# A change to a kernel

A Trainium2 kernel in raw Bass. Each change is traced through the code before it is run; then its result is given, and at the end why.

## The inputs

From the reference program:

~~~python
kernel_name = 'mk_gnn_ffn_d1_gnn_r8_61ea5e'
~~~

The reference program's inputs, by name, type and shape:

~~~text
x: float32 [12500, 256]
src: int32 [200000]
dst: int32 [200000]
L0_gnn_W_s: float32 [256, 256]
L0_gnn_W_t: float32 [256, 256]
L0_gnn_W_attn: float32 [1, 256]
L0_gnn_W_fc: float32 [256, 256]
L0_gnn_b_fc: float32 [256]
L0_ffn_router_w1: float32 [256, 128]
L0_ffn_router_b1: float32 [128]
L0_ffn_router_w2: float32 [128, 6]
L0_ffn_router_b2: float32 [6]
L0_ffn_expert_w1: float32 [6, 256, 256]
L0_ffn_expert_b1: float32 [6, 256]
L0_ffn_expert_w2: float32 [6, 256, 256]
L0_ffn_expert_b2: float32 [6, 256]
L0_ffn_expert_w3: float32 [6, 256, 256]
L0_ffn_expert_b3: float32 [6, 256]
~~~

## The kernel

This version passes the check below. Parts that the changes do not touch are left out, as marked.

~~~python
from contextlib import ExitStack
import concourse.bass as bass
from concourse import mybir
F32, I32 = mybir.dt.float32, mybir.dt.int32
ALU, ACT, AX = mybir.AluOpType, mybir.ActivationFunctionType, mybir.AxisListType
P = 128
D = 256
KD = D // P
EXPERTS = 6
SLOTS = 18
WIN = P * SLOTS
SUBS = 3
# ... lines 13 to 16 left out
SPAN_SLOTS = PARTS * TILES
SPAN = PARTS * STRETCH
# ... lines 19 to 25 left out
def gat_moe(nc, a, out):
# ... lines 27 to 45 left out
    def tile(name, shape, dt=F32, on=root):
        return on.enter_context(nc.sbuf_tensor(name, shape, dt))
    def bank(name, on, shape=(P, 512)):
        return on.enter_context(nc.psum_tensor(name, list(shape), F32))
    def sem(name, on):
        return on.enter_context(nc.semaphore(name))
    ticks = root.enter_context(nc.semaphore("ticks"))
    def hold(engine, semaphore, value):
        engine.wait_ge(semaphore, value)
        engine.sem_inc(ticks, 1)
    def load_window(engine, start, tiles, loaded):
        for to, of in tiles:
            engine.dma_start(to, of[bass.ds(start, WIN)].rearrange("(p k) -> p k", k=SLOTS)).then_inc(loaded, 16)
    with root:
# ... lines 60 to 100 left out
        late_weights = sem("late_weights", root)
        per_row = n_edges // edge_rows
        pieces = per_row // PIECE
        with ExitStack() as s:
# ... lines 105 to 127 left out
            begins_in, begin_ok, width_ok = (sem(n, s) for n in ("begins_in", "begin_ok", "width_ok"))
            attn_in, counted, zeroed, base_ok, sign_ok = (sem(n, s) for n in ("attn_in", "counted", "zeroed", "base_ok", "sign_ok"))
            dst_in, last_ok, below_ok, count_ok, piece_ok = (sem(n, s) for n in ("dst_in", "last_ok", "below_ok", "count_ok", "piece_ok"))
            row_in, first_ok, inside_ok, start_ok, stored = (sem(n, s) for n in ("row_in", "first_ok", "inside_ok", "start_ok", "stored"))
            with nc.Block() as block:
# ... lines 133 to 176 left out
                def _(dve):
# ... lines 178 to 186 left out
                    dve.tensor_tensor(below[:, :, :], last_f[:, :].unsqueeze(1).to_broadcast([edge_rows, blocks, pieces]),
                                      block_base[0:edge_rows, :].unsqueeze(2).to_broadcast([edge_rows, blocks, pieces]),
                                      ALU.is_lt).then_inc(below_ok, 1)
# ... lines 190 to 200 left out
                    dve.tensor_scalar(w_sign[:, 0:D], w_attn[:, :], 0.0, 2 * (1 - NEG_SLOPE), ALU.is_ge, ALU.mult).then_inc(sign_ok, 1)
                    dve.scalar_tensor_tensor(w_abs[:, :], w_attn[:, :], -1.0, w_attn[:, :], ALU.mult, ALU.max).then_inc(sign_ok, 1)
                    for part in range(2):
                        for k in range(KD):
                            dve.scalar_tensor_tensor(unused[:, k, part, :], w_st[:, k, part, 0:D], 1.0, w_attn[:, :], ALU.mult, ALU.mult,
                                                     accum_out=w_st[:, k, part, D:D + 1]).then_inc(sign_ok, 1)
                    dve.wait_ge(sign_ok, 2 + 2 * KD)
                    dve.tensor_scalar(w_st[:, :, :, D + 1:FW], w_st[:, :, :, D:D + 1], -1.0, None, ALU.mult).then_inc(sign_ok, 1)
                    for part in range(2):
                        w_part = w_st[:, :, part, 0:D]
                        dve.tensor_tensor(w_part, w_part, w_abs[:, :].unsqueeze(1).to_broadcast([P, KD, D]), ALU.mult).then_inc(sign_ok, 1)
# ... lines 212 to 218 left out
                    dve.tensor_scalar(inside[:, :], piece_row[:, :], first_node[:, :], None, ALU.is_lt).then_inc(inside_ok, 1)
# ... lines 220 to 222 left out
                    dve.scalar_tensor_tensor(start_f[:, :], piece_f[:, :], float(PIECE), inside_sum[:, :],
                                             ALU.mult, ALU.add).then_inc(start_ok, 1)
                    dve.wait_ge(start_ok, 1)
                    dve.tensor_copy(start_i[:, :], start_f[:, :]).then_inc(start_ok, 1)
                    dve.tensor_scalar(edge_at[:, blocks:blocks + 1], ones[0:1, 0:1], float(n_edges), None, ALU.mult)
# ... lines 228 to 230 left out
                    dve.tensor_tensor(width[:, :], edge_at[:, 1:blocks + 1], edge_at[:, 0:blocks], ALU.subtract).then_inc(width_ok, 1)
# ... lines 232 to 237 left out
        with ExitStack() as s:
# ... lines 239 to 248 left out
            x_loaded = [sem(f"x_loaded{l}", s) for l in range(lanes)]
            proj_stored = [sem(f"proj_stored{l}", s) for l in range(lanes)]
            stats_ok, moments_ok, var_ok, std_ok, rstd_ok, f_ok, turned_ok, ft_ok, product_ok, proj_ok = (
                sem("p_" + n, s) for n in ("stats", "moments", "var", "std", "rstd", "f", "turned", "ft", "product", "proj"))
# ... lines 253 to 256 left out
            with nc.Block() as block:
# ... lines 258 to 274 left out
                def _(dve):
                    def step(r, first):
# ... lines 277 to 280 left out
                        hold(dve, stats_ok, r + 1)
# ... lines 282 to 289 left out
                        for l in range(lanes):
                            if not first:
                                dve.wait_ge(turned_ok, (r - 1) * lanes + l + 1)
                            dve.tensor_scalar(f[l][:, :], x_in[l][:, :], moments[:, l, 0:1], rstd[:, l, :],
                                              ALU.subtract, ALU.mult).then_inc(f_ok, 1)
# ... lines 295 to 310 left out
                        if not first or l >= product_banks:
                            pe.wait_ge(proj_ok, n + 1 - bank_free(l, product_banks))
                        for k in range(KD):
                            for part in range(2):
                                last = pe.matmul(product[l % product_banks][part][:, 0:FW], f_t[l][:, k, :], w_st[:, k, part, :],
                                                 start=k == 0, stop=k == KD - 1)
                        last.then_inc(product_ok, 1)
                    def step(r, first):
                        turn(r, 0, first)
                        for l in range(1, lanes):
                            turn(r, l, first)
                            project(r, l - 1, first)
                        project(r, lanes - 1, first)
                    step(0, True)
                    with pe.Fori(1, rounds) as r:
                        step(r, False)
                @block.scalar
                def _(act):
                    def copy_turned(r, l, first):
                        act.wait_ge(turned_ok, r * lanes + l + 1)
                        if not first:
                            act.wait_ge(proj_stored[l], 48 * r)
                        act.activation(f_t[l][:, :, :], turned[l % turn_banks][:, 0:D].rearrange("p (k n) -> p k n", k=KD), ACT.Copy).then_inc(ft_ok, 1)
                    def copy_product(r, l):
                        act.wait_ge(product_ok, r * lanes + l + 1)
                        for part in range(2):
                            last = act.activation(proj[l][:, part, :], product[l % product_banks][part][:, 0:FW], ACT.Copy)
                        last.then_inc(proj_ok, 1)
                        act.wait_ge(proj_ok, r * lanes + l + 1)
                        act.dma_start(rows_of(ps_table, r, l), proj[l][:, 0, :]).then_inc(proj_stored[l], 16)
                    def root(r):
                        act.wait_ge(var_ok, r + 1)
                        act.activation(std[:, :, :], std[:, :, :], ACT.Sqrt).then_inc(std_ok, 1)
                    def step(r, first, more):
                        copy_turned(r, 0, first)
                        for l in range(1, lanes):
                            copy_turned(r, l, first)
                            copy_product(r, l - 1)
                            if more and l == ROOT_AT:
                                root(r + 1)
                        copy_product(r, lanes - 1)
                    root(0)
                    step(0, True, True)
                    with act.Fori(1, rounds - 1) as r:
                        step(r, False, True)
                    step(rounds - 1, False, False)
                    for l in range(lanes):
                        act.wait_ge(proj_stored[l], 48 * rounds)
        node_terms = tile("node_terms", [P, blocks, 2])
        ring, z_ring = 12, 6
        HOT_FROM, HOT_SLOTS = 4, 3
        OPEN_AT, PART_AT = 14, (16, 20)
        SCORE_AT, HI_AT, LO_AT = 1, 2, (4, 7, 10)
        steps = spans // 2
        STEP_SLOTS = 2 * SPAN_SLOTS
        FEATS = 3
        FEAT_AT = (8, 22, 36)
        FIRST_AT = SPAN_SLOTS + 5
        assert (PAIRS - HOT_FROM) * HOT_SLOTS == SPAN_SLOTS and STEP_SLOTS % ring == 0 and STEP_SLOTS % z_ring == 0
        assert FEATS * (steps - 1) < blocks <= FEATS * steps
        with ExitStack() as s:
            idx = [tile(f"sc_idx{h}", [P, SPAN_SLOTS], I32, s) for h in range(2)]
            dst_cols = [tile(f"sc_dst{h}", [P, SPAN_SLOTS], I32, s) for h in range(2)]
            dst_row = [tile(f"sc_dst_row{h}", [P, SPAN], I32, s) for h in range(2)]
            pt_block = [tile(f"pt_block{h}", [P, PARTS, FW], F32, s) for h in range(2)]
            ft_block = [tile(f"ft_block{j}", [P, KD, P], F32, s) for j in range(FEATS)]
            feat_block = [tile(f"feat_block{j}", [P, D], F32, s) for j in range(FEATS)]
            one_hot = [tile(f"one_hot{h}", [P, SPAN], F32, s) for h in range(2)]
            local = [tile(f"local{h}", [P, SPAN_SLOTS], F32, s) for h in range(2)]
            at_least = [tile(f"at_least{h}", [P, SPAN_SLOTS], F32, s) for h in range(2)]
            gap = [tile(f"sc_gap{h}", [P, SPAN_SLOTS], F32, s) for h in range(2)]
            src_part = [tile(f"src_part{h}", [P, 2, SPAN_SLOTS], I32, s) for h in range(2)]
            weight = [tile(f"weight{h}", [P, SPAN_SLOTS], F32, s) for h in range(2)]
            lo_hot = [tile(f"lo_hot{h}", [P, SPAN_SLOTS, P], F32, s) for h in range(2)]
            hi_hot = [tile(f"hi_hot{h}", [P, SPAN_SLOTS, blocks], F32, s) for h in range(2)]
            z = [tile(f"z{r}", [P, FW], F32, s) for r in range(ring)]
            first_most = tile("first_most", [P, 1], F32, s)
            first_row = tile("first_row", [1, 1], F32, s)
            taken_off = tile("taken_off", [P, 1], F32, s)
            pt_rows = [bank(f"pt_rows{r}", s) for r in range(z_ring)]
# ... lines 391 to 399 stand in the diff
                sem("sc_" + n, s) for n in ("less", "weighed", "block", "block_kept", "e_stored"))
            ft_loaded = [sem(f"sc_ft_loaded{j}", s) for j in range(FEATS)]
            feat_stored = [sem(f"sc_feat_stored{j}", s) for j in range(FEATS)]
            first_ok, first_turned = (sem("sc_" + n, s) for n in ("first", "first_turned"))
            def span_of(table, b):
                return table[bass.ds(b * SPAN, SPAN)].rearrange("(j p k) -> p j k", j=PARTS, k=TILES)
            def by_part(t):
                return t[:, :].rearrange("p (j k) -> p j k", j=PARTS)
            def feats(g):
                return range(FEATS) if not isinstance(g, int) or g < steps - 1 else range(blocks - FEATS * (steps - 1))
            with nc.Block() as block:
                @block.sync
                def _(sp):
                    def load_features(g, j, first):
                        if not first:
                            hold(sp, block_ok, FEATS * (g - 1) + j + 1)
                        sp.dma_start(ft_block[j][:, :, :], ft_table[bass.ds((FEATS * g + j) * P, P), :]).then_inc(ft_loaded[j], 16)
                    def store_scores(b):
                        hold(sp, score_ok, b + 1)
                        sp.dma_start(span_of(e_flat, b), e_all[:, bass.ds(b * SPAN_SLOTS, SPAN_SLOTS)].rearrange("p (j k) -> p j k", j=PARTS)).then_inc(e_stored, 16)
                    def step(g, first):
                        for h in range(2):
                            b = 2 * g + h
                            at = [sp.value_load(bases[0:1, bass.ds(PARTS * b + j, 1)], min_val=0, max_val=nodes - P) for j in range(PARTS)]
# ... lines 424 to 430 stand in the diff
                            sp.dma_start(dst_row[h][:, :], a["dst"][bass.ds(b * SPAN, SPAN)].partition_broadcast(P)).then_inc(loaded[h], 16)
                            for j in feats(g):
                                if (j > 0) == (h > 0):
                                    load_features(g, j, first)
                            if not first:
                                store_scores(b - 2)
                    step(0, True)
                    for to, of in late_loads:
                        sp.dma_start(to, of).then_inc(late_weights, 16)
                    with sp.Fori(1, steps - 1) as g:
                        step(g, False)
                    step(steps - 1, False)
                    for h in range(2):
                        store_scores(spans - 2 + h)
                    sp.wait_ge(e_stored, 16 * spans)
                @block.gpsimd
                def _(gp):
                    def step(g, first):
# ... lines 449 to 455 stand in the diff
                            gp.indirect_dma_start(z[r][:, :], None, ps_table,
                                                  bass.IndirectOffsetOnAxis(ap=idx[h][:, k:k + 1], axis=0),
                                                  compute_op=ALU.add).then_inc(gathered[r // 2], 16)
                    step(0, True)
                    with gp.Fori(1, steps) as g:
                        step(g, False)
                @block.tensor
                def _(pe):
                    def add_exps(b, h, slots):
                        if slots[0] == 0:
                            pe.wait_ge(lo_hot_ok, 3 * (b + 1))
                            pe.wait_ge(weighed_ok, b + 1)
                        for k in slots:
                            ends = isinstance(b, int)
                            last = pe.matmul(node_sums[:, 0:blocks], lo_hot[h][:, k, :], hi_hot[h][:, k, :],
                                             start=ends and b == 0 and k == 0, stop=ends and b == spans - 1 and k == SPAN_SLOTS - 1,
                                             skip_group_check=True)
                        if slots[-1] == SPAN_SLOTS - 1:
                            last.then_inc(added, 1)
                    def block_features(g, j, first):
                        pe.wait_ge(ft_loaded[j], 16 * (g + 1))
                        if not (first and j == 0):
                            pe.wait_ge(block_kept, FEATS * g + j)
                        for k in range(KD):
                            last = pe.matmul(block_bank[:, 0:D], ft_block[j][:, k, :], w_fc[:, k, :], start=k == 0, stop=k == KD - 1)
                        last.then_inc(block_ok, 1)
                    def first_maximum():
                        pe.wait_ge(first_ok, 1)
                        pe.wait_ge(block_kept, 2)
                        pe.transpose(block_bank[0:1, 0:P], first_most[:, :], ident[:, :]).then_inc(first_turned, 1)
                        pe.wait_ge(first_ok, 2)
                        pe.matmul(block_bank[:, P:P + 1], ones[0:1, :], first_row[:, :], start=True, stop=True).then_inc(first_turned, 1)
                    def step(g, first):
                        for q in range(STEP_SLOTS):
# ... lines 490 to 496 stand in the diff
                                pe.wait_ge(z_ok, n - z_ring + 1)
                            pe.matmul(pt_rows[r][:, 0:FW], one_hot[h][:, part * STRETCH + k:(part + 1) * STRETCH:TILES],
                                      pt_block[h][:, part, :], start=True, stop=True).then_inc(pt_ok, 1)
                            if first and q == FIRST_AT:
                                first_maximum()
                            if q in FEAT_AT and FEAT_AT.index(q) in feats(g):
                                if first and q > FIRST_AT:
                                    pe.wait_ge(taken_ok, 1)
                                block_features(g, FEAT_AT.index(q), first)
                            pair = q % SPAN_SLOTS // 2
                            if not first and q % 2 and pair >= HOT_FROM:
                                at = (pair - HOT_FROM) * HOT_SLOTS
                                add_exps(2 * g + h - 2, h, range(at, at + HOT_SLOTS))
                    step(0, True)
                    step(1, False)
                    with pe.Fori(2, steps - 1) as g:
                        step(g, False)
                    step(steps - 1, False)
                    for h in range(2):
                        add_exps(spans - 2 + h, h, range(SPAN_SLOTS))
                @block.scalar
                def _(act):
                    def exps(b, h):
                        act.wait_ge(less_ok, b + 1)
                        act.activation(weight[h][:, :], weight[h][:, :], ACT.Exp).then_inc(exp_ok, 1)
                    def weigh_rows(b, h, slots):
                        if slots[0] == 0:
                            act.wait_ge(exp_ok, b + 1)
                            act.wait_ge(hi_hot_ok, b + 1)
                        for k in slots:
                            last = act.activation(hi_hot[h][:, k, :], hi_hot[h][:, k, :], ACT.Copy, scale=weight[h][:, k:k + 1])
                        if slots[-1] == SPAN_SLOTS - 1:
                            last.then_inc(weighed_ok, 1)
                    def keep_features(g, j, first):
                        m = FEATS * g + j
                        act.wait_ge(block_ok, m + 1)
                        if not first:
                            act.wait_ge(feat_stored[j], 16 * g)
                        act.activation(feat_block[j][:, :], block_bank[:, 0:D], ACT.Copy).then_inc(block_kept, 1)
                        act.wait_ge(block_kept, m + 1)
                        act.dma_start(feat[bass.ds(m * P, P), 0:D], feat_block[j][:, :]).then_inc(feat_stored[j], 16)
                    def step(g, first):
                        for q in range(STEP_SLOTS):
                            h, r, n = q // SPAN_SLOTS, q % ring, STEP_SLOTS * g + q
                            if q - 1 in FEAT_AT and FEAT_AT.index(q - 1) in feats(g):
                                keep_features(g, FEAT_AT.index(q - 1), first)
                            act.wait_ge(pt_ok, n + 1)
                            if not first or q >= ring:
                                act.wait_ge(dot_ok, n - ring + 1)
                            act.activation(z[r][:, :], pt_rows[q % z_ring][:, 0:FW], ACT.Copy).then_inc(z_ok, 1)
                            if not (first and h == 0):
                                b = 2 * g + h - 1
                                if q % SPAN_SLOTS == 6:
                                    exps(b, 1 - h)
                                pair = q % SPAN_SLOTS // 2
                                if q % 2 and pair >= HOT_FROM:
                                    at = (pair - HOT_FROM) * HOT_SLOTS
                                    weigh_rows(b, 1 - h, range(at, at + HOT_SLOTS))
                    step(0, True)
                    with act.Fori(1, steps - 1) as g:
                        step(g, False)
                    step(steps - 1, False)
                    for j in range(FEATS):
                        act.wait_ge(feat_stored[j], 16 * (steps if j in feats(steps - 1) else steps - 1))
                    exps(spans - 1, 1)
                    weigh_rows(spans - 1, 1, range(SPAN_SLOTS))
                @block.vector
                def _(dve):
                    def dot(g, q, r):
                        if q % 2 == 0:
                            dve.wait_ge(gathered[r // 2], 32 * (STEP_SLOTS // ring * g + q // ring + 1))
                        dve.scalar_tensor_tensor(z[r][:, :], z[r][:, :], 0.0, w_sign[:, :],
# ... lines 569 to 590 stand in the diff
                        some = slice(part * STRETCH, (part + 1) * STRETCH)
                        dve.tensor_tensor(one_hot[h][:, some], dst_row[h][:, some],
                                          node_of[:, bass.ds(PARTS * (2 * g + h) + part, 1)].to_broadcast([P, STRETCH]),
                                          ALU.is_equal).then_inc(one_hot_ok, 1)
                    def score(b, h):
                        some = bass.ds(b * SPAN_SLOTS, SPAN_SLOTS)
                        dve.wait_ge(dot_ok, SPAN_SLOTS * (b + 1))
                        dve.tensor_tensor(e_all[:, some], e_all[:, some], valid_all[:, some], ALU.mult).then_inc(kept_ok, 1)
                        dve.wait_ge(kept_ok, b + 1)
                        dve.tensor_tensor(e_all[:, some], e_all[:, some], gap[h][:, :], ALU.add).then_inc(score_ok, 1)
                    def hi_rows(b, h, first):
                        dve.wait_ge(part_ok, 2 * b + 2)
                        if not first:
                            dve.wait_ge(added, b - 1)
                        dve.tensor_tensor(hi_hot[h][:, :, :], src_part[h][:, 0, :].unsqueeze(2).to_broadcast([P, SPAN_SLOTS, blocks]),
                                          iota[:, 0:blocks].unsqueeze(1).to_broadcast([P, SPAN_SLOTS, blocks]),
                                          ALU.is_equal).then_inc(hi_hot_ok, 1)
                    def less(b, h):
                        dve.wait_ge(taken_ok, 1)
                        dve.wait_ge(score_ok, b + 1)
                        dve.scalar_tensor_tensor(weight[h][:, :], e_all[:, bass.ds(b * SPAN_SLOTS, SPAN_SLOTS)], taken_off[:, :],
                                                 limits[:, 1:2].to_broadcast([P, SPAN_SLOTS]), ALU.subtract, ALU.min).then_inc(less_ok, 1)
                    def lo_rows(h, third):
                        some = slice(third * SPAN_SLOTS // 3, (third + 1) * SPAN_SLOTS // 3)
                        dve.tensor_tensor(lo_hot[h][:, some, :], src_part[h][:, 1, some].unsqueeze(2).to_broadcast([P, SPAN_SLOTS // 3, P]),
                                          iota[:, :].unsqueeze(1).to_broadcast([P, SPAN_SLOTS // 3, P]), ALU.is_equal).then_inc(lo_hot_ok, 1)
                    def first_maximum():
                        dve.wait_ge(score_ok, 1)
                        dve.tensor_reduce(first_most[:, :], e_all[:, 0:SPAN_SLOTS], AX.X, ALU.max).then_inc(first_ok, 1)
                        dve.wait_ge(first_turned, 1)
                        dve.tensor_reduce(first_row[:, :], block_bank[0:1, 0:P], AX.X, ALU.max).then_inc(first_ok, 1)
                        dve.wait_ge(first_turned, 2)
                        dve.tensor_copy(taken_off[:, :], block_bank[:, P:P + 1]).then_inc(taken_ok, 1)
                    def step(g, first, more=True):
                        for q in range(STEP_SLOTS):
                            h, k, b = q // SPAN_SLOTS, q % SPAN_SLOTS, 2 * g + q // SPAN_SLOTS - 1
                            if more or h == 0:
                                if k == OPEN_AT:
                                    open_span(g + h, 1 - h, first and h == 0)
                                if k in PART_AT:
                                    one_hot_part(g + h, 1 - h, PART_AT.index(k))
                            dot(g, q, q % ring)
                            if first and h == 0:
                                continue
                            if k == SCORE_AT:
                                score(b, 1 - h)
                                if first:
                                    first_maximum()
                            if k == HI_AT:
                                hi_rows(b, 1 - h, first or (isinstance(g, int) and g == 1 and h == 0))
                                less(b, 1 - h)
                            if k in LO_AT:
                                lo_rows(1 - h, LO_AT.index(k))
                    open_span(0, 0, True)
                    for part in range(PARTS):
                        one_hot_part(0, 0, part)
                    step(0, True)
                    step(1, False)
                    with dve.Fori(2, steps - 1) as g:
                        step(g, False)
                    step(steps - 1, False, False)
                    score(spans - 1, 1)
                    hi_rows(spans - 1, 1, False)
                    less(spans - 1, 1)
                    for third in range(3):
                        lo_rows(1, third)
            masked = lo_hot[0][:, :, :].rearrange("p k n -> p (k n)")[:, 0:cols]
            gaps = hi_hot[0][:, :, :].rearrange("p k n -> p (k n)")[:, 0:cols]
            extreme = at_least[0]
            turned_sb = tile("turned_sb", [1, 2], F32, s)
            verdict = tile("verdict", [P, 8], F32, s)
            rescale = tile("rescale", [P, 2], F32, s)
            total = tile("total", [P, blocks], F32, s)
            step_ok, found_ok, turned_ok, row_ok, spread_ok, off_ok, scale_ok, terms_ok, stored = (
                sem("j_" + n, s) for n in ("step", "found", "turned", "row", "spread", "off", "scale", "terms", "stored"))
            with nc.Block() as block:
                @block.vector
                def _(dve):
                    dve.tensor_tensor(masked, e_all[:, :], valid_all[:, :], ALU.mult).then_inc(step_ok, 1)
                    dve.tensor_scalar(gaps, valid_all[:, :], BIG, -BIG, ALU.mult, ALU.add).then_inc(step_ok, 1)
# ... lines 671 to 673 left out
                    dve.tensor_tensor(masked, gaps, masked, ALU.subtract).then_inc(step_ok, 1)
# ... lines 675 to 682 left out
                    dve.tensor_tensor(rescale[:, 0:1], taken_off[:, :], shift[:, 0:1], ALU.subtract).then_inc(off_ok, 1)
# ... lines 684 to 686 left out
                    dve.tensor_scalar(verdict[:, 2:3], rescale[:, 0:1], -RANGE_MAX, None, ALU.is_ge).then_inc(step_ok, 1)
                    dve.wait_ge(step_ok, 7)
                    dve.scalar_tensor_tensor(verdict[:, 3:4], verdict[:, 0:1], RANGE_MAX, verdict[:, 1:2],
                                             ALU.is_le, ALU.mult).then_inc(step_ok, 1)
                    dve.wait_ge(step_ok, 8)
                    dve.tensor_tensor(verdict[:, 4:5], verdict[:, 3:4], verdict[:, 2:3], ALU.mult).then_inc(step_ok, 1)
                    dve.wait_ge(step_ok, 9)
                    dve.scalar_tensor_tensor(fits[0:1, :], widest[:, :], float(WIN), verdict[0:1, 4:5], ALU.is_le, ALU.mult)
                    dve.wait_ge(scale_ok, 1)
                    dve.tensor_scalar(total[:, :], node_sums[:, 0:blocks], rescale[:, 1:2], 1e-37, ALU.mult, ALU.max).then_inc(step_ok, 1)
# ... lines 697 to 718 left out
        with ExitStack() as s:
            idx = tile("any_idx", [P, SLOTS], I32, s)
# ... lines 721 to 726 left out
            loaded, clamped, gathered, sum_ok, dot_ok, end_ok, stored = (
                sem("any_" + n, s) for n in ("loaded", "clamped", "gathered", "sum", "dot", "end", "stored"))
            with nc.Block() as block:
                @block.sync
                def _(sp):
                    fit = sp.value_load(fits[0:1, 0:1], min_val=0, max_val=1)
                    with sp.If(fit == 0):
                        with sp.Fori(0, all_windows) as w:
                            hold(sp, dot_ok, SLOTS * (w + 1))
                            load_window(sp, w * WIN, ((idx[:, :], a["src"]), (dst_cols[:, :], a["dst"])), loaded)
# ... lines 737 to 741 left out
                def _(gp):
                    fit = gp.value_load(fits[0:1, 0:1], min_val=0, max_val=1)
                    with gp.If(fit == 0):
                        with gp.Fori(0, all_windows) as w:
                            hold(gp, loaded, 32 * (w + 1))
                            hold(gp, clamped, w + 2)
                            for k in range(SLOTS):
                                hold(gp, dot_ok, SLOTS * (w + 1) + k)
                                gp.indirect_dma_start(ps_row[:, :], None, ps_table,
                                                      bass.IndirectOffsetOnAxis(ap=idx[:, k:k + 1], axis=0)).then_inc(gathered, 16)
# ... lines 752 to 754 left out
                def _(dve):
                    fit = dve.value_load(fits[0:1, 0:1], min_val=0, max_val=1)
                    with dve.If(fit == 0):
                        dve.sem_inc(clamped, 1)
                        dve.sem_inc(sum_ok, SLOTS)
                        dve.sem_inc(dot_ok, SLOTS)
                        with dve.Fori(0, all_windows) as w:
                            dve.wait_ge(loaded, 32 * (w + 1))
                            dve.tensor_scalar(valid_all[:, bass.ds(w * SLOTS, SLOTS)], dst_cols[:, :], float(nodes), None, ALU.is_lt)
                            dve.tensor_scalar(dst_idx[:, :], dst_cols[:, :], float(nodes - 1), None, ALU.min).then_inc(clamped, 1)
                            for k in range(SLOTS):
                                dve.wait_ge(gathered, 32 * (SLOTS * w + k + 1))
                                dve.wait_ge(dot_ok, SLOTS * (w + 1) + k)
                                dve.tensor_tensor(z[:, :], ps_row[:, :], pt_row[:, :], ALU.add).then_inc(sum_ok, 1)
                                dve.wait_ge(sum_ok, SLOTS * (w + 1) + k + 1)
                                dve.scalar_tensor_tensor(z[:, :], z[:, :], 0.0, w_sign[:, :], ALU.max, ALU.mult,
                                                         accum_out=e_all[:, bass.ds(w * SLOTS + k, 1)]).then_inc(dot_ok, 1)
# ... lines 772 to 774 left out
                        dve.tensor_scalar(gap[:, whole], valid_all[:, whole], BIG, -BIG, ALU.mult, ALU.add).then_inc(end_ok, 1)
                        dve.tensor_tensor(e_all[:, whole], e_all[:, whole], valid_all[:, whole], ALU.mult).then_inc(end_ok, 1)
                        dve.wait_ge(end_ok, 3)
                        dve.tensor_tensor(e_all[:, whole], e_all[:, whole], gap[:, whole], ALU.add).then_inc(end_ok, 1)
        with ExitStack() as s:
# ... lines 780 to 786 left out
            loaded, went, exp_in, exp_out, stored = (sem("node_" + n, s) for n in ("loaded", "went", "exp_in", "exp_out", "stored"))
            MAX_STEPS, SUM_STEPS, OPEN_STEPS, CLOSE_STEPS = 6, 5, 2, 3
            BLOCK_STEPS = OPEN_STEPS + all_windows * (MAX_STEPS + SUM_STEPS) + CLOSE_STEPS
            with nc.Block() as block:
                @block.sync
                def _(sp):
                    fit = sp.value_load(fits[0:1, 0:1], min_val=0, max_val=1)
                    with sp.If(fit == 0):
                        def load(w):
                            sp.dma_start(src_row[:, :], a["src"][bass.ds(w * WIN, WIN)].partition_broadcast(P)).then_inc(loaded, 16)
                            sp.dma_start(e_row[:, :], e_flat[bass.ds(w * WIN, WIN)].partition_broadcast(P)).then_inc(loaded, 16)
                        with sp.Fori(0, blocks) as b:
                            with sp.Fori(0, all_windows) as w:
                                hold(sp, went, b * BLOCK_STEPS + OPEN_STEPS + w * MAX_STEPS)
                                load(w)
                            with sp.Fori(0, all_windows) as w:
                                hold(sp, went, b * BLOCK_STEPS + OPEN_STEPS + all_windows * MAX_STEPS + w * SUM_STEPS)
# ... lines 804 to 816 left out
                def _(dve):
                    fit = dve.value_load(fits[0:1, 0:1], min_val=0, max_val=1)
                    with dve.If(fit == 0):
                        with dve.Fori(0, blocks) as b:
                            base = b * BLOCK_STEPS
                            dve.tensor_scalar(most[:, :], ones[:, 0:1], -BIG, None, ALU.mult).then_inc(went, 1)
                            dve.tensor_scalar(total[:, :], ones[:, 0:1], 0.0, None, ALU.mult).then_inc(went, 1)
                            with dve.Fori(0, all_windows) as w:
                                at = base + OPEN_STEPS + w * MAX_STEPS
                                hold(dve, went, at)
                                dve.wait_ge(loaded, 32 * (b * (2 * all_windows) + w + 1))
                                dve.tensor_scalar(mine[:, :], src_row[:, :], node_id[:, bass.ds(b, 1)], None, ALU.is_equal).then_inc(went, 1)
                                dve.wait_ge(went, at + 1)
                                dve.tensor_scalar(gap[:, :], mine[:, :], BIG, -BIG, ALU.mult, ALU.add).then_inc(went, 1)
                                dve.tensor_tensor(e_row[:, :], e_row[:, :], mine[:, :], ALU.mult).then_inc(went, 1)
# ... lines 832 to 837 left out
                            with dve.Fori(0, all_windows) as w:
                                at = base + OPEN_STEPS + all_windows * MAX_STEPS + w * SUM_STEPS
                                hold(dve, went, at)
                                dve.wait_ge(loaded, 32 * (b * (2 * all_windows) + all_windows + w + 1))
                                dve.tensor_scalar(mine[:, :], src_row[:, :], node_id[:, bass.ds(b, 1)], None, ALU.is_equal).then_inc(went, 1)
                                dve.tensor_scalar(e_row[:, :], e_row[:, :], most[:, :], 0.0, ALU.subtract, ALU.min).then_inc(exp_in, 1)
                                dve.wait_ge(exp_out, b * all_windows + w + 1)
                                dve.wait_ge(went, at + 1)
                                dve.tensor_tensor(e_row[:, :], e_row[:, :], mine[:, :], ALU.mult).then_inc(went, 1)
# ... lines 847 to 856 left out
                            hold(dve, went, close + 3)
        with ExitStack() as s:
            idx = [tile(f"mx_idx{h}", [P, SLOTS], I32, s) for h in range(2)]
            dst_cols = [tile(f"mx_dst{h}", [P, SLOTS], I32, s) for h in range(2)]
            e_cols = [tile(f"mx_e{h}", [P, SLOTS], F32, s) for h in range(2)]
            local = [tile(f"mx_local{h}", [P, SLOTS], F32, s) for h in range(2)]
# ... lines 863 to 892 left out
            loaded = [sem(f"mx_loaded{h}", s) for h in range(2)]
            gathered = [sem(f"mx_gathered{h}", s) for h in range(2)]
            local_ok, diff_ok, min_ok, exp_ok, alpha_ok, hot_ok, used = (
                [sem(f"mx_{n}{h}", s) for h in range(2)] for n in ("local", "diff", "min", "exp", "alpha", "hot", "used"))
            res_ok, x1_ok, stats_ok, moments_ok, var_ok, std_ok, rstd_ok, f1_ok = (
                [sem(f"mx_{n}{h}", s) for h in range(2)]
                for n in ("res", "x1", "stats", "moments", "var", "std", "rstd", "f1"))
            x_loaded, f1_turned, f1_t_ok, rh_ok, rh_t_ok, logit_ok, share_ok, share_turned, share_t_ok, bias_ok = (
                sem("mx_" + n, s) for n in ("x_loaded", "f1_turned", "f1_t", "rh", "rh_t", "logit", "share",
                                            "share_turned", "share_t", "bias"))
            made_ok = [sem(f"mx_made{i}", s) for i in range(3)]
            kept_ok = [sem(f"mx_kept{i}", s) for i in range(3)]
            out_stored = sem("mx_out_stored", s)
            route = sem("mx_route", s)
            mixed_free = sem("mx_mixed_free", s)
            cleared = sem("mx_cleared", s)
            added = [sem(f"mx_added{h}", s) for h in range(2)]
            def x_rows(table, g):
                return table[bass.ds(g, 1), :, :, :].rearrange("a p h c -> (a p) h c")
            def window_load(sp, start, h, n, first):
                if not first:
                    hold(sp, hot_ok[h], SUBS * n - SUBS + 1)
                load_window(sp, start, ((idx[h][:, :], a["src"]), (dst_cols[h][:, :], a["dst"]), (e_cols[h][:, :], e_flat)), loaded[h])
            def window_gather(gp, h, n, first, credit=0):
                hold(gp, loaded[h], 48 * (n + 1 - credit))
                for k in range(SLOTS):
                    if not first and k % SUB_SLOTS == 0:
                        hold(gp, used[h], SUBS * n - SUBS + k // SUB_SLOTS + 1)
                    gp.indirect_dma_start(f_rows[h][:, k, :], None, feat,
                                          bass.IndirectOffsetOnAxis(ap=idx[h][:, k:k + 1], axis=0)).then_inc(gathered[h], 16)
            def window_weights(dve, h, n, first, b, credit=0):
                dve.wait_ge(loaded[h], 48 * (n + 1 - credit))
                if not first:
                    dve.wait_ge(used[h], SUBS * n)
                dve.tensor_scalar(local[h][:, :], dst_cols[h][:, :], block_base[:, bass.ds(b, 1)], None,
                                  ALU.subtract).then_inc(local_ok[h], 1)
                dve.wait_ge(gathered[h], SLOTS * 16 * (n + 1 - credit))
                dve.tensor_tensor(alpha[h][:, :].unsqueeze(2), e_cols[h][:, :].unsqueeze(2),
                                  f_rows[h][:, :, D:D + 1], ALU.subtract).then_inc(diff_ok[h], 1)
# ... lines 932 to 936 left out
            def window_alpha(dve, h, n):
                dve.wait_ge(exp_ok[h], n + 1)
                dve.tensor_tensor(alpha[h][:, :].unsqueeze(2), alpha[h][:, :].unsqueeze(2), f_rows[h][:, :, D + 1:D + 2],
                                  ALU.mult).then_inc(alpha_ok[h], 1)
                dve.wait_ge(alpha_ok[h], n + 1)
            def window_hot(dve, h, sub):
                for k in range(sub * SUB_SLOTS, (sub + 1) * SUB_SLOTS):
                    last = dve.tensor_scalar(alpha_hot[h][:, k, :], iota[:, :], local[h][:, k:k + 1], alpha[h][:, k:k + 1],
                                             ALU.is_equal, ALU.mult)
# ... lines 946 to 955 left out
            def graph_norm(dve, h, g, sums, sums_ok, sums_at, credit=0):
# ... lines 957 to 963 left out
                hold(dve, stats_ok[h], g + 1)
# ... lines 965 to 970 left out
            def graph_features(dve, h, g):
# ... lines 972 to 974 left out
                dve.tensor_scalar(f1[h][:, :], x1[h][:, :], moments[h][:, 0:1], rstd[h][:, :],
                                  ALU.subtract, ALU.mult).then_inc(f1_ok[h], 1)
# ... lines 977 to 1000 left out
            def route_top(dve, m):
# ... lines 1002 to 1005 left out
                hold(dve, route, at + 1)
# ... lines 1007 to 1009 left out
                dve.tensor_tensor(less_top[:, :, :], logits[:, :, :], top[:, :, 0:1].to_broadcast([P, 2, 8]), ALU.subtract).then_inc(route, 1)
# ... lines 1011 to 1013 left out
            def route_probs(dve, m):
# ... lines 1015 to 1020 left out
                dve.tensor_tensor(exps[:, :, :], exps[:, :, :], norm[:, :, 1:2].to_broadcast([P, 2, 8]), ALU.mult).then_inc(route, 1)
                hold(dve, route, at + 8)
# ... lines 1023 to 1025 left out
                hold(dve, route, at + 9)
# ... lines 1027 to 1031 left out
                dve.tensor_tensor(norm[:, :, 0:1], top[:, :, 1:2], top[:, :, 0:1], ALU.subtract).then_inc(route, 1)
# ... lines 1033 to 1035 left out
            def route_shares(dve, m):
# ... lines 1037 to 1046 left out
                dve.tensor_tensor(norm[:, :, 1:2], norm[:, :, 1:2], norm[:, :, 0:1], ALU.mult).then_inc(share_ok, 1)
                dve.wait_ge(share_ok, base + 3)
                for h in range(2):
                    last = dve.tensor_scalar(share[:, h, :], pick[:, h, 0, :], norm[:, h, 0:1], None, ALU.mult)
                last.then_inc(share_ok, 1)
                dve.wait_ge(share_ok, base + 4)
                for h in range(2):
                    last = dve.scalar_tensor_tensor(share[:, h, :], pick[:, h, 1, :], norm[:, h, 1:2], share[:, h, :], ALU.mult, ALU.add)
# ... lines 1055 to 1110 left out
            def expert_add(dve, m, e):
                dve.wait_ge(made_ok[2], EXPERTS * m + e + 1)
                dve.wait_ge(kept_ok[2], (EXPERTS + 1) * m + e + 1)
                for h in range(2):
                    last = dve.scalar_tensor_tensor(mixed[:, h, :], down_bank(e)[:, h * D:(h + 1) * D], share[:, h, e:e + 1],
                                                    mixed[:, h, :], ALU.mult, ALU.add)
# ... lines 1117 to 1126 left out
            with nc.Block() as block:
# ... lines 1128 to 1330 left out
                def _(dve):
# ... lines 1332 to 1385 left out
                    def any_edges():
                        for h in range(2):
                            for semaphore in (local_ok[h], diff_ok[h], min_ok[h], alpha_ok[h], res_ok[h], x1_ok[h],
# ... lines 1389 to 1393 left out
                        with dve.Fori(0, groups) as g:
                            for h in range(2):
                                dve.memset(agg[h][:, :], 0.0).then_inc(cleared, 1)
                                hold(dve, cleared, 2 * g + h + 1)
# ... lines 1398 to 1415 left out
def layout(inputs):
# ... lines 1417 to 1419 left out
    x, src, dst = inputs["x"], inputs["src"], inputs["dst"]
    padded = -(-x.shape[0] // (2 * P)) * 2 * P
    more = -(-src.shape[0] // SPAN) * SPAN + WIN - src.shape[0]
    no_node = np.full(more, 1 << 20, dst.dtype)
    arrays = {
        "x": c(np.concatenate([x, np.zeros((padded - x.shape[0], D), x.dtype)])),
        "src": c(np.concatenate([src, np.zeros(more, src.dtype)])),
# ... lines 1427 to 1442 left out
    return arrays, src.shape[0], padded
# ... lines 1444 to 1456 left out
~~~

## The check

Each version is built for the chip and then run in the instruction-level simulator with its race detector on. The run must end, and the outputs must be finite and agree with the reference within bounds. A version can fail by a data race, a semaphore race, a deadlock, NaN or inf, wrong values, a read of memory that it has not written, or a refusal by the build. The simulator fills memory that was never written with NaN and refuses most reads of bytes that still belong to an earlier tile.

## Change 1, to the kernel above

~~~diff
--- before.py
+++ after.py
@@ -391,9 +391,10 @@
             node_sums = bank("node_sums", s)
             block_bank = bank("block_bank", s)
             loaded = [sem(f"sc_loaded{h}", s) for h in range(2)]
+            idx_in = [sem(f"sc_idx_in{h}", s) for h in range(2)]
             gathered = [sem(f"sc_gathered{r}", s) for r in range(ring // 2)]
-            local_ok, least_ok, one_hot_ok, pt_ok, z_ok, dot_ok, valid_ok = (
-                sem("sc_" + n, s) for n in ("local", "least", "one_hot", "pt", "z", "dot", "valid"))
+            open_ok, one_hot_ok, pt_ok, z_ok, dot_ok = (
+                sem("sc_" + n, s) for n in ("open", "one_hot", "pt", "z", "dot"))
             part_ok, kept_ok, score_ok, exp_ok, hi_hot_ok, lo_hot_ok, added, taken_ok = (
                 sem("sc_" + n, s) for n in ("part", "kept", "score", "exp", "hi_hot", "lo_hot", "added", "taken"))
             less_ok, weighed_ok, block_ok, block_kept, e_stored = (
@@ -424,7 +425,7 @@
                             if not first:
                                 hold(sp, dot_ok, STEP_SLOTS * g + SPAN_SLOTS * (h - 1))
                                 hold(sp, part_ok, 2 * (b - 1))
-                            sp.dma_start(by_part(idx[h]), span_of(a["src"], b)).then_inc(loaded[h], 16)
+                            sp.dma_start(by_part(idx[h]), span_of(a["src"], b)).then_inc(idx_in[h], 16)
                             sp.dma_start(by_part(dst_cols[h]), span_of(a["dst"], b)).then_inc(loaded[h], 16)
                             for j in range(PARTS):
                                 sp.dma_start(pt_block[h][:, j, :], pt_table[bass.ds(at[j], P), :]).then_inc(loaded[h], 16)
@@ -449,7 +450,7 @@
                         for q in range(STEP_SLOTS):
                             h, r, n = q // SPAN_SLOTS, q % ring, STEP_SLOTS * g + q
                             if q % SPAN_SLOTS == 0:
-                                hold(gp, loaded[h], 80 * (g + 1))
+                                hold(gp, idx_in[h], 16 * (g + 1))
                             if q % 2 == 0:
                                 hold(gp, z_ok, n + 2)
                             k = q % SPAN_SLOTS
@@ -490,7 +491,7 @@
                             h, r, n = q // SPAN_SLOTS, q % z_ring, STEP_SLOTS * g + q
                             part, k = divmod(q % SPAN_SLOTS, TILES)
                             if q % SPAN_SLOTS == 0:
-                                pe.wait_ge(loaded[h], 80 * (g + 1))
+                                pe.wait_ge(loaded[h], 64 * (g + 1))
                             if k == 0:
                                 pe.wait_ge(one_hot_ok, PARTS * (2 * g + h) + part + 1)
                             if not first or q >= z_ring:
@@ -569,22 +570,23 @@
                                                  ALU.max, ALU.mult, accum_out=e_all[:, bass.ds(STEP_SLOTS * g + q, 1)]).then_inc(dot_ok, 1)
                     def open_span(g, h, first=False):
                         b = 2 * g + h
-                        dve.wait_ge(loaded[h], 80 * (g + 1))
+                        dve.wait_ge(idx_in[h], 16 * (g + 1))
+                        dve.wait_ge(loaded[h], 64 * (g + 1))
                         dve.tensor_tensor(by_part(local[h]), by_part(dst_cols[h]),
                                           base[:, bass.ds(PARTS * b, PARTS)].unsqueeze(2).to_broadcast([P, PARTS, TILES]),
-                                          ALU.subtract).then_inc(local_ok, 1)
+                                          ALU.subtract).then_inc(open_ok, 1)
                         if not first:
                             dve.wait_ge(lo_hot_ok, 3 * (b - 1))
                         for part, op in ((0, ALU.logical_shift_right), (1, ALU.bitwise_and)):
                             dve.tensor_tensor(src_part[h][:, part, :], idx[h][:, :], shifts[:, part:part + 1].to_broadcast([P, SPAN_SLOTS]),
                                               op).then_inc(part_ok, 1)
-                        dve.wait_ge(local_ok, b + 1)
+                        dve.wait_ge(open_ok, 3 * b + 1)
                         dve.scalar_tensor_tensor(at_least[h][:, :], local[h][:, :], 0.0, ones[:, 0:SPAN_SLOTS],
-                                                 ALU.is_ge, ALU.mult).then_inc(least_ok, 1)
-                        dve.wait_ge(least_ok, b + 1)
+                                                 ALU.is_ge, ALU.mult).then_inc(open_ok, 1)
+                        dve.wait_ge(open_ok, 3 * b + 2)
                         dve.scalar_tensor_tensor(valid_all[:, bass.ds(b * SPAN_SLOTS, SPAN_SLOTS)], local[h][:, :], float(P),
-                                                 at_least[h][:, :], ALU.is_lt, ALU.mult).then_inc(valid_ok, 1)
-                        dve.wait_ge(valid_ok, b + 1)
+                                                 at_least[h][:, :], ALU.is_lt, ALU.mult).then_inc(open_ok, 1)
+                        dve.wait_ge(open_ok, 3 * b + 3)
                         dve.scalar_tensor_tensor(gap[h][:, :], valid_all[:, bass.ds(b * SPAN_SLOTS, SPAN_SLOTS)], 1.0,
                                                  limits[:, 0:1].to_broadcast([P, SPAN_SLOTS]), ALU.subtract, ALU.mult)
                     def one_hot_part(g, h, part):
~~~

### Trace

1. The diff, hunk by hunk.
 - Hunk 1 adds `idx_in[0..1]`, drops `local_ok`, `least_ok` and `valid_ok`, and adds `open_ok`.
 - Hunk 2: the load of `idx[h]` increments `idx_in[h]` instead of `loaded[h]`.
 - Hunk 3: the gather queue holds on `idx_in[h]` at `16 * (g + 1)`.
 - Hunk 4: the tensor engine waits for `loaded[h]` at `64 * (g + 1)`.
 - Hunk 5: `open_span` waits on both load semaphores, and its three chained counters become one `open_ok` with targets `3 * b + 1`, `+ 2`, `+ 3`.
 - No buffer, bank or shape changes.

2. Semaphore budget and names. Removed: `local`, `least`, `valid`, three. Added: `open` and two of `idx_in`, three. The net is zero, so the semaphore budget is no tighter. The tuple has five names on the left and five strings on the right. Is a removed name still used? The printed scoring block has no further `least_ok`, `valid_ok` or scalar `local_ok`. The mixing section defines its own `local_ok` list before using it. No stale use is visible.

3. The count on `loaded[h]`. Per span, what remains is `dst_cols` 16, `pt_block` 16 per part, and `dst_row` 16. The old 80 was idx 16 + dst 16 + 16·PARTS + row 16, so PARTS is 2, which agrees with `PART_AT = (16, 20)` and `HI_AT, LO_AT` working on two-part spans. The new sum is 16 + 32 + 16 = 64. At g=0 the target is 64, at g=1 it is 128, and at g=steps-1 it is 64·steps. Each target equals everything issued up to that step, so no target is out of reach or short.

4. Can a partial sum be met by a later span's transfers? The Trainium skill's DMA page warns that transfers in flight together on one semaphore can fill a count early, and that only the full count means landed. Here the target is the full total of a group, so the question is whether the next group on the same `h` can start before the waits pass. The sync engine first executes `hold(sp, dot_ok, STEP_SLOTS * g + SPAN_SLOTS * (h - 1))`, that is, SPAN_SLOTS·(b-1), which is every dot of spans 0 to b-2. It also holds `part_ok` at 2·(b-1), both shifts of span b-2. The dots of span b-2 follow the tensor engine's wait on `loaded[h]` (matmul, `pt_ok`, copy, `z_ok`, gather, `gathered`, dot). The shifts follow the Vector engine's waits. For b=2 the holds are SPAN_SLOTS and 2, which are span 0 alone. For b=7 they are 6·SPAN_SLOTS and 12. Both waiters are past before the next increment.

5. The same for `idx_in[h]`, one transfer of 16 per span. The waiters are the gather queue at 16(g+1) and the Vector engine at 16(g+1). The gather queue's wait precedes its gathers, then `gathered`, then the dots, then `dot_ok`. The Vector engine's wait precedes the `part_ok` increments. The sync engine holds both counters before it issues the next `idx[h]` load. For g=1, h=0 the target 32 needs the load after span 0. No two loads of one half overlap, so a wait is met by one set of increments.

6. Who now reads without the wait that covered the bytes? The gather queue used to wait for all five loads. Its instruction reads `idx[h][:, k:k + 1]`, `ps_table` and, through `compute_op=ALU.add`, `z[r]`. The index bytes land before `idx_in` reaches 16(g+1). `z[r]` is covered by `hold(gp, z_ok, n + 2)` at even q: for q=0, `z_ok` ≥ 2 covers z[0] and z[1]. At n=50 it is 52. `ps_table` belongs to an earlier block. It has no need for `pt_block`, `dst_cols` or `dst_row`.

7. The tensor engine reads `one_hot[h]` and `pt_block[h]` and never `idx[h]`. `pt_block` is covered by 64(g+1), and `one_hot` by `one_hot_ok`. Dropping the index transfer from its wait loses nothing.

8. The Vector engine in `open_span` reads `dst_cols[h]` (loaded) and `idx[h]` in the two shifts. Both waits stand at the top. `one_hot_part` reads `dst_row[h]` with no wait of its own, but every call follows the `open_span` of the same span on the same engine: `open_span(0, 0, True)` precedes the two opening parts, and in a step k=14 precedes 16 and 20. The 64 includes the `dst_row` transfer.

9. Overwrites of `idx[h]`. Its readers are the gathers of span b-2 and its shifts. The gathers finish before the dots, because `dot` waits on `gathered[r // 2]` at even q. The shifts finish before `part_ok`. The sync engine holds both. `dst_cols[h]` of span b-2 is read by the `local` subtraction, whose `open_ok` increment is waited for by the Vector engine itself before that span's dots, and `dot_ok` reaches the sync engine after that. Closed.

10. The merged counter. Order of opens: prologue b=0; step g opens b=2g+1 at h=0 and b=2g+2 at h=1; the last step with `more` False opens only b=2·steps-1 = spans-1. So b runs 0, 1, 2, … with no gap or repeat. For b=0: the subtraction makes 1, wait 1; `at_least` makes 2, wait 2; `valid_all` makes 3, wait 3. For b=1 the targets are 4, 5, 6. For b=5, entry is 15 and the targets are 16, 17, 18. For spans-1 they end at 3·spans. The two shifts in between increment only `part_ok`, so they cannot advance this count.

11. Could a merged counter be met by the wrong instruction? Before each increment the engine has waited for the preceding one: `3 * b + 3` is waited for before the `gap` operation and so before the next span's subtraction. Only one increment is ever outstanding. This is the explicit semaphore between dependent Vector instructions, which the Trainium skill's VectorE page gives as one cure for a stale read. `local`, `at_least` and `valid_all` are each read after the wait on their own writer.

12. `gap[h]` has no increment, before or after. Its reader in `score` waits for `dot_ok` at SPAN_SLOTS·(b+1), whose dots include ones issued after the `gap` operation on the same strict-FIFO queue, with many instructions between. The diff moves neither side.

13. Progress. The gather queue now passes its first hold earlier and never later. The tensor engine waits on a subset of what it waited on. The Vector engine waits on the same five transfers, split in two. None of those transfers depends on anything new, since the holds ahead of them are unaltered. No cycle is added. The loop targets `3 * b + 1` are affine in g, as `3 * (b - 1)` on `lo_hot_ok` already is.

14. Weighing. The counts 16 and 64 match the transfers, every reader keeps a wait on its own bytes, and `open_ok` holds at most one pending increment. The riskiest new access is the gather's early read of `idx[h]`, closed by `hold(gp, idx_in[h], 16 * (g + 1))`, while its accumulate target is closed by `hold(gp, z_ok, n + 2)`. The forecast is a pass.

Verdict before the run: it passes the check (chance of passing: 95 in 100).

### Result

The version passed the check. It also gave the right result on a Trainium2 chip.

## Why change 1 passed

A near version failed with a semaphore race:

~~~text
SemaphoreRace: SP (I-978) increments semaphore 153:sc_idx_in from 16 to 32 and is not ordered after Pool (I-1296)'s wait for it >= 16, which can be met by SP (I-946) (incremented it to 16) and also by this update: on hardware the wait may pass after either.
~~~

From that version to this one:

~~~diff
--- before.py
+++ after.py
@@ -392,7 +392,8 @@
             block_bank = bank("block_bank", s)
             loaded = [sem(f"sc_loaded{h}", s) for h in range(2)]
+            idx_in = [sem(f"sc_idx_in{h}", s) for h in range(2)]
             gathered = [sem(f"sc_gathered{r}", s) for r in range(ring // 2)]
-            open_ok, idx_in, one_hot_ok, pt_ok, z_ok, dot_ok = (
-                sem("sc_" + n, s) for n in ("open", "idx_in", "one_hot", "pt", "z", "dot"))
+            open_ok, one_hot_ok, pt_ok, z_ok, dot_ok = (
+                sem("sc_" + n, s) for n in ("open", "one_hot", "pt", "z", "dot"))
             part_ok, kept_ok, score_ok, exp_ok, hi_hot_ok, lo_hot_ok, added, taken_ok = (
                 sem("sc_" + n, s) for n in ("part", "kept", "score", "exp", "hi_hot", "lo_hot", "added", "taken"))
@@ -425,5 +426,5 @@
                                 hold(sp, dot_ok, STEP_SLOTS * g + SPAN_SLOTS * (h - 1))
                                 hold(sp, part_ok, 2 * (b - 1))
-                            sp.dma_start(by_part(idx[h]), span_of(a["src"], b)).then_inc(idx_in, 16)
+                            sp.dma_start(by_part(idx[h]), span_of(a["src"], b)).then_inc(idx_in[h], 16)
                             sp.dma_start(by_part(dst_cols[h]), span_of(a["dst"], b)).then_inc(loaded[h], 16)
                             for j in range(PARTS):
@@ -450,5 +451,5 @@
                             h, r, n = q // SPAN_SLOTS, q % ring, STEP_SLOTS * g + q
                             if q % SPAN_SLOTS == 0:
-                                hold(gp, idx_in, 16 * (2 * g + h + 1))
+                                hold(gp, idx_in[h], 16 * (g + 1))
                             if q % 2 == 0:
                                 hold(gp, z_ok, n + 2)
@@ -570,5 +571,5 @@
                     def open_span(g, h, first=False):
                         b = 2 * g + h
-                        dve.wait_ge(idx_in, 16 * (b + 1))
+                        dve.wait_ge(idx_in[h], 16 * (g + 1))
                         dve.wait_ge(loaded[h], 64 * (g + 1))
                         dve.tensor_tensor(by_part(local[h]), by_part(dst_cols[h]),
~~~

The riskiest line is the gather's wait, `hold(gp, idx_in[h], 16 * (g + 1))`. In `step(0, True)` the `if not first:` holds are skipped, so the sync engine issues the `idx` loads of spans 0 and 1 with other loads between them but no wait on a reader.

The near version counted both on one `idx_in`. Its message shows SP (I-978) raising that semaphore from 16 to 32, unordered after Pool (I-1296)'s wait for 16, which I-946 also meets. The message names no tiles. I-946 and I-978 are likely the span 0 and span 1 loads, and I-1296 the `hold(gp, idx_in, 16 * (2 * g + h + 1))` of span 0.

The message gives the race rule. The Trainium skill's DMA page gives the chip's reason: two transfers in flight on one semaphore can fill a count before the first has landed, so each in-flight slot needs its own.

`idx_in[h]` supplies that. The next load on the same half is span b+2. It waits in `hold(sp, dot_ok, STEP_SLOTS * g + SPAN_SLOTS * (h - 1))` for all dots through span b, which follow the gather's wait. `hold(sp, part_ok, 2 * (b - 1))` likewise covers `open_span`'s wait, since the shifts follow it.

The trace in hindsight. The forecast was right. Step 5 decided it: one load per half in flight, with both waiters passed before the next increment.

Step 3 is false in its support for PARTS, "`HI_AT, LO_AT` working on two-part spans". `HI_AT` is one call over the whole span and `LO_AT` starts three thirds. PARTS = 2 follows from 80 = 16 + 16 + 16·PARTS + 16 and from `PART_AT`'s two entries. PARTS itself stands on a left-out line, so that step is an inference. Step 2 could search only printed lines for removed names; the build and the pass settle that doubt. The 64 target, the `3 * b + 1` to `3 * b + 3` counts and the holds recount correctly.

To carry over. When a load is moved to a semaphore of its own, check whether two such loads can be in flight before the first wait, the unheld first trip included. If they can, give each buffer half its own semaphore, and check that the hold before reuse covers every waiter, or at least the increments that its wait counts.
